# Decoder layer: scan block, cross-attention and routed experts

A Trainium2 kernel in raw Bass, and a series of changes to it. Each change is traced through the code, then its result is given.

The kernel treats tokens in batches of 256: `stage1` projects, scans and normalises a batch, `head` runs eight attention heads on it, and `route` selects experts; `expert` then applies each expert, and `finish` normalises and stores all tokens. Every piece of work is registered by `op` or `dma` with an engine, a list of waits and a rank. `order` simulates the engines and fixes one queue per engine, and `emit` turns the listed waits into semaphore waits. Most matrix products run as three products of split high and low parts into PSUM, where `PW` is `bank(4)` and `D0` carries the Q projections and those of V without its context rows. The bursts of `keep_warm` are matmuls whose results are never used; they have the highest ranks, so they fill the gaps in the tensor queue.

## The inputs

The reference program's inputs, by name, type and shape:

~~~text
x: float32 [16, 256, 256]
ctx_1024: float32 [16, 77, 256]
L0_attn_in_w: float32 [512, 256]
L0_attn_in_b: float32 [512]
L0_attn_conv_w: float32 [512, 1, 4]
L0_attn_conv_b: float32 [512]
L0_attn_xp_w: float32 [32, 512]
L0_attn_xp_b: float32 [32]
L0_attn_out_w: float32 [256, 16]
L0_attn_out_b: float32 [256]
L0_xattn_gamma_media: float32 [256]
L0_xattn_beta_media: float32 [256]
L0_xattn_gamma_lat: float32 [256]
L0_xattn_beta_lat: float32 [256]
L0_xattn_Wq: float32 [256, 1024]
L0_xattn_bq: float32 [1024]
L0_xattn_Wkv: float32 [256, 2048]
L0_xattn_bkv: float32 [2048]
L0_xattn_Wo: float32 [1024, 256]
L0_xattn_bo: float32 [256]
L0_ffn_expert_embeddings: float32 [8, 256]
L0_ffn_first_linear: float32 [8, 512, 256]
L0_ffn_second_linear: float32 [8, 256, 512]
~~~

## The kernel

This version passes the check below. Parts that the changes do not touch are left out, as marked.

~~~python
from contextlib import ExitStack
import concourse.bass as bass
from concourse import mybir
ACT = mybir.ActivationFunctionType
ALU = mybir.AluOpType
AX = mybir.AxisListType
F32 = mybir.dt.float32
F32R = mybir.dt.float32r
BF16 = mybir.dt.bfloat16
U32 = mybir.dt.uint32
H = 8
E = 8
NC = 77
NK = 333
NP = 334
ROW = 272
EPS = 1e-5
FAR = 65536.0
C_INB, C_CB, C_CW, C_XPB, C_BQ, C_BKV, C_GM, C_BM, C_GL, C_BL, C_E = 0, 4, 8, 24, 25, 33, 49, 51, 53, 55, 57
C_END = 73
K_ID, K_TRI, K_IOTA, K_BASE, K_TOK, K_DUMP = 0, 128, 256, 272, 288, 290
K_END = 294
RANK = dict(Q=-1.3, K=-1.3, q=-1.2, k=-1.2, V=-1.0, Vc=-1.0, v=-1.0, vc=-1.0, S=-0.6, m=-0.5, x=-0.5, r=-0.4,
            T0=0.0, T1=0.0, pt0=0.0, pt1=0.0, PV=0.3, o=0.3, W=0.6, s1=-4.0, s1x=8.0, rt=8.0, rtx=2.0,
            wt=0.0, wv=0.0, ws=0.0, wg=0.0, gs=1, kvl=1, xl=1, pc=1, fT=-0.55)
WARM0 = ["one"] * 4 + ["inw0.h", "inw0.l", "hp0.1", "z0.0.0", "z0.0.1", "z0.1.2", "z0.2.1", "z0.2.2", "z0.2.3",
         "th0.0", "g0.0", "th0.1", "g0.1", "gs0.0.l", "ea0", "tb0", "a0", "zb0", "bb0", "scan0", "yh0.0", "ys0.l",
         "y10", "n10.s0", "n10.s1", "n10.v", "n10.r", "n10.n", "n10.z0", "lt0.0", "lt0.1", "kv0.h"]
WARM1 = ["y2{}", "n4{}.s0", "n4{}.v", "n4{}.r", "n4{}.a1", "x2t{}.h", "lgc{}", "l8{}", "e{}", "oh1.1.{}", "pos{}",
         "v8{}", "sx{}", "sx{}", "sx{}", "sx{}", "sx{}", "sx{}", "sx{}", "sx{}", "sx{}", "sx{}", "sx{}", "sx{}", "sx{}", "sx{}", "sx{}", "sx{}", "sx{}", "ld.g0", "ie0", "fx0.0.h", "fx0.0.l"]
class Program:
    LAG = {"tensor": dict(tensor=200, scalar=197, vector=196, gpsimd=200, sync=100),
           "scalar": dict(tensor=300, scalar=150, vector=152, gpsimd=175, sync=100),
           "vector": dict(tensor=256, scalar=128, vector=127, gpsimd=155, sync=100),
           "gpsimd": dict(tensor=200, scalar=110, vector=58, gpsimd=88, sync=100),
           "sync": dict(tensor=100, scalar=100, vector=100, gpsimd=100, sync=100)}
    WAIT = dict(tensor=RANK["wt"], vector=RANK["wv"], scalar=RANK["ws"], gpsimd=RANK["wg"], sync=0.0)
    def __init__(self, nc, sem):
        self.nc = nc
        self.sem = sem
        self.ops = {}
        self.turns = {}
    def op(self, engine, name, waits, cost, rank, issue):
        assert name not in self.ops, name
        self.ops[name] = dict(engine=engine, name=name, waits=list(waits), cost=cost, rank=rank,
                              issue=issue, slot=None, late=0.0, move=0.0)
    def dma(self, engine, name, waits, slot, rank, issue, cost=470.0, kb=256):
        self.op(engine, name, waits, cost, rank, issue)
        self.ops[name].update(slot=slot, late=1900.0, move=kb * 1024 / 350.0)
    def order(self):
        for o in self.ops.values():
            o["waits"] = [w for w in o["waits"] if w is not None]
            for w in o["waits"]:
                assert w in self.ops, (o["name"], w)
        left = {n: len(set(o["waits"])) for n, o in self.ops.items()}
        after = {}
        for n, o in self.ops.items():
            for w in set(o["waits"]):
                after.setdefault(w, []).append(n)
        ready, end, moved = {}, {}, 0.0
        engines = sorted({o["engine"] for o in self.ops.values()})
        cand = {g: [] for g in engines}
        free = {g: 0.0 for g in engines}
        queue = {g: [] for g in engines}
        for n, o in self.ops.items():
            if not left[n]:
                ready[n] = 0.0
                cand[o["engine"]].append(n)
        todo = len(self.ops)
        while todo:
            best = None
            for g in engines:
                if cand[g]:
                    s = max(free[g], min(ready[n] for n in cand[g]))
                    if best is None or s < best[0]:
                        best = (s, g)
            assert best is not None, [n for n in left if left[n]][:20]
            s, g = best
            near = s + self.WAIT[g]
            n = min((n for n in cand[g] if ready[n] <= near), key=lambda n: (self.ops[n]["rank"], ready[n]))
            s = max(s, ready[n])
            cand[g].remove(n)
            o = self.ops[n]
            free[g] = s + o["cost"]
            end[n] = free[g]
            if o["slot"]:
                moved = max(moved, free[g] + 700.0) + o["move"]
                end[n] = moved + 1100.0
            queue[g].append(o)
            todo -= 1
            for m in after.get(n, ()):
                left[m] -= 1
                if not left[m]:
                    ready[m] = max(end[w] + self.LAG[self.ops[w]["engine"]][self.ops[m]["engine"]]
                                   for w in self.ops[m]["waits"])
                    cand[self.ops[m]["engine"]].append(m)
        self.planned = max(end.values())
        self.endt = end
        return queue
    def emit(self):
        queue = self.order()
        wanted = {w for o in self.ops.values() for w in o["waits"]}
        count, mark = {}, {}
        for g, ops in queue.items():
# ... lines 105 to 112 left out
        def run(g):
            def body(eng):
                seen = {}
                for o in queue.get(g, ()):
                    need = {}
                    for w in o["waits"]:
                        s, v = mark[w]
                        need[s] = max(v, need.get(s, 0))
                    for s, v in need.items():
                        if seen.get(s, 0) < v:
                            eng.wait_ge(sems[s], v)
                            seen[s] = v
                    last = o["issue"](eng)
                    if o["name"] in mark:
                        last.then_inc(sems[mark[o["name"]][0]], 16 if o["slot"] else 1)
            return body
        with self.nc.Block() as block:
# ... lines 130 to 134 left out
def decoder_layer(nc, x, xT, ctx_in, cols, consts, in_w, xp_w, out_w, Wq, Wkv, Wo, bo, w1, w2, out):
    NT = x.shape[0]
    RK = RANK
    NB = NT // 256
    CAP = NT // E
    CT = CAP // 128
    NI = NB * H
    SCALE = 128.0 ** -0.5
    xs = nc.dram_tensor("xs", [NT, ROW], F32, kind="Internal").ap()
    acc = nc.dram_tensor("acc", [NT + CAP, 256], F32, kind="Internal").ap()
    es = ExitStack()
    with es:
        sem = lambda name: es.enter_context(nc.semaphore(name))
        P = Program(nc, sem)
        op, dma = P.op, P.dma
        class Arena:
            def __init__(self, name, size, dt):
                self.t = es.enter_context(nc.sbuf_tensor(name, [128, size], dt))
                self.size, self.at = size, 0
            def take(self, *shape, at=None):
                n = 1
                for d in shape:
# ... lines 157 to 167 left out
        R = Arena("R", 37200, F32R)
        F = Arena("F", 14700, F32)
        WQ = [R.take(2, 1024) for _ in range(2)]
        r_wkv = R.at
        WKV = [R.take(2, 2048) for _ in range(2)]
        r_wo = R.at
        WO = [R.take(8, 256) for _ in range(2)]
        r_s1 = R.at
        INW = [R.take(2, 512) for _ in range(2)]
        XPW = [R.take(4, 80) for _ in range(2)]
        OW = R.take(256)
        XS = [R.take(2, 256) for _ in range(2)]
        GS = [R.take(4, 256) for _ in range(2)]
        YS = R.take(256)
        XT2 = [R.take(2, 256) for _ in range(2)]
        ES = R.take(2, 40)
        KV = [[R.take(2, NP) for _ in range(2)] for _ in range(2)]
        QS = [[R.take(256) for _ in range(2)] for _ in range(3)]
        KS = [[R.take(NP) for _ in range(2)] for _ in range(3)]
        VS = [[R.take(3, 256) for _ in range(2)] for _ in range(2)]
        PTS = [[R.take(768) for _ in range(2)] for _ in range(2)]
        OS = [[R.take(256) for _ in range(2)] for _ in range(2)]
        FW1 = [[R.take(2, 512, at=b + 1024 * k) for k in range(2)] for b in (r_s1, r_wkv)]
        FW2 = [[R.take(4, 256, at=b + 2048 + 1024 * k) for k in range(2)] for b in (r_s1, r_wkv)]
        FX = [[R.take(2, CAP, at=r_wkv + 4096 + 2048 * s + 2 * CAP * k) for k in range(2)] for s in range(2)]
        FI = [[R.take(4, CAP, at=b + 4 * CAP * k) for k in range(2)] for b in (0, r_wo)]
        CO = F.take(C_END)
        KO = F.take(K_END)
        BQS = F.take(H)
        HXB = F.take(1)
        MH = F.take(4)
        RUN = F.take(E)
        BO = F.take(256)
        f_s1 = F.at
        XTR = [F.take(2, 256) for _ in range(2)]
        XR = [F.take(2, 256) for _ in range(2)]
        HP = F.take(4, 259)
        Z = F.take(4, 256)
        ZP = F.take(256)
        TH = F.take(4, 256)
        A, TB, ZB, YF = [F.take(256) for _ in range(4)]
# ... lines 209 to 211 left out
        LT = F.take(2, 256)
        CR = F.take(256)
        CZ = F.take(256)
        CTX = F.take(2, NC)
# ... lines 216 to 218 left out
        PM = [F.take(2, NP) for _ in range(2)]
# ... lines 220 to 222 left out
        LGT = F.take(256)
        LG = F.take(2, 8)
        M8 = F.take(2, 8)
        IF = F.take(2, 2)
        DW = F.take(2, 4)
        GT = F.take(2)
        OH = F.take(2, 2, 8)
        V8 = F.take(2, 8)
        G8 = F.take(2, 8)
        PR = F.take(2, 2, 8)
        SL = F.take(2, 2)
        NM = F.take(2, 2)
        RS = F.take(2, 2)
# ... lines 236 to 239 left out
        STG = [F.take(1024, at=k) for k in (f_pm, f_x1b, f_z1)]
        INIT = F.take(CT, ROW, at=f_y2 - 4 * ROW)
        INIT_ALL = F.take(4 * ROW, at=f_y2 - 4 * ROW)
        XSL = [F.take(CT, ROW, at=f_s1 + 5400 + CT * ROW * s) for s in range(2)]
        YO = [F.take(CT, 256, at=f_s1 + 5400 + 2 * 1088 + CT * 256 * s) for s in range(2)]
        RW1 = [F.take(2, 512, at=f_s1 + 2048 * s) for s in range(2)]
        RW2 = [F.take(4, 256, at=f_s1 + 2048 * s + 1024) for s in range(2)]
        NCH = NT // 256
        AC = [F.take(2, 256, at=f_s1 + 512 * s) for s in range(NCH)]
        assert f_s1 + 5400 + 2 * 1088 + 2 * 1024 <= f_y2 and f_s1 + 512 * NCH <= f_y2
        I8 = es.enter_context(nc.sbuf_tensor("I8", [128, 2, 8], U32))
        IX = es.enter_context(nc.sbuf_tensor("IX", [128, 2, 4], U32))
        IE = es.enter_context(nc.sbuf_tensor("IE", [128, 2, 4], U32))
        TRI = es.enter_context(nc.sbuf_tensor("TRI", [128, 128], BF16))
        ONE = es.enter_context(nc.sbuf_tensor("ONE", [128, 128], BF16))
        OHB = es.enter_context(nc.sbuf_tensor("OHB", [128, 2, 8], BF16))
        PS = es.enter_context(nc.psum_tensor("PS", [128, 8 * 512], F32))
        bank = lambda k: PS[:, 512 * k:512 * (k + 1)]
        SA = [bank(0), bank(1)]
        PT = PS[:, 1024:1024 + 768]
        PO = PS[:, 1024 + 768:2048]
        PW = bank(4)
# ... lines 262 to 266 left out
        pc = lambda n: 150 + 2.1 * n
        def hi_lo(tag, raw, hi, lo, n, waits, rank, scale=1.0, free=(), lo_on="vector", rows=slice(0, 128)):
            op("scalar", tag + ".h", [*waits, *free], ac(n), rank,
               lambda e: e.activation(hi, raw, ACT.Copy, scale=scale))
            if lo_on == "gpsimd":
                op("gpsimd", tag + ".l", [tag + ".h", *waits, *free], pc(n), rank,
                   lambda e: e.tensor_tensor(lo, raw, hi.bitcast(F32), ALU.subtract))
                return
            op("vector", tag + ".l", [tag + ".h", *waits, *free], tc(n), rank,
               lambda e: e.scalar_tensor_tensor(lo, raw, scale, hi.bitcast(F32), ALU.mult, ALU.subtract))
        def split3(e, dst, w, xr, first, last):
            for n, (i, j) in enumerate(((0, 0), (0, 1), (1, 0))):
                r = e.matmul(dst, w[i], xr[j], start=first and n == 0, stop=last and n == 2,
                             skip_group_check=True)
            return r
# ... lines 282 to 310 left out
        STG_FREE = ["wv1.l", "wo1.l"]
        XPR = F.take(4, 32, at=f_y2)
        OWR = F.take(256, at=f_y2 + 128)
# ... lines 314 to 337 left out
        XPW_OK = ["xpw0.l", "xpw1.l", "xpw.s0", "xpw.s1"]
        OW_OK = ["ow0", "ow1", "ow.l", "ys.z"]
        op("gpsimd", "es.z", [], 100, -40, lambda e: e.memset(ES.bitcast(F32), 0.0))
        CE = CO[:, C_E:C_E + 16].rearrange("p (a b) -> p a b", a=2)
# ... lines 342 to 360 left out
        INIT_OK = "init.acc"
        def norm(tag, kind, src, dst, waits, rank, free=(), again=(), rows=128, tiles=2,
                 on=("vector", "scalar")):
            st, mv, rs, nr = stats[kind]
            r = slice(0, rows)
            ag = list(again)
            for t in range(tiles):
                op("vector", f"{tag}.s{t}", [*waits, *ag], 345, rank,
                   lambda e, t=t: e.bn_stats(st[r, t, :], src(t)))
                op("vector", f"{tag}.m{t}", [f"{tag}.s{t}", *ag], 80, rank,
# ... lines 371 to 379 left out
            for t in range(tiles):
                if on[t] == "scalar":
                    op("scalar", f"{tag}.a{t}", [f"{tag}.n", *free], 409, rank,
                       lambda e, t=t: e.activation(dst(t), src(t), ACT.Identity, bias=nr[r, t:t + 1],
                                                   scale=rs[r, t:t + 1]))
                    continue
                op("vector", f"{tag}.a{t}", [f"{tag}.r", *free], 330, rank,
                   lambda e, t=t: e.tensor_scalar(dst(t), src(t), mv[r, t, 0:1], rs[r, t:t + 1],
                                                  ALU.subtract, ALU.mult))
            return [f"{tag}.a{t}" for t in range(tiles)]
        d2_order, d2_end = [], {}
        def d2(name, ends):
            d2_end[name] = ends
        for k in range(0, NB + 1):
            n, r = k + 1, k - 1
            if n < NB:
                d2_order += [f"cT{n}", f"in{n}.0", f"in{n}.1"]
            if r >= 0:
                d2_order += [f"rT{r}", f"lg{r}", f"lgT{r}"]
            if n < NB:
                d2_order += [f"xp{n}"]
            if r >= 0:
                d2_order += [f"cum{r}"]
            if n < NB:
                d2_order += [f"out{n}", f"zT{n}"]
        d2_place = {n: k for k, n in enumerate(d2_order)}
        def d2_turn(name):
            k = d2_place.get(name, 0)
            return ("turn", d2_order[k - 1]) if k else None
        def stage1(b):
            s = b % 2
            aside = lambda k: "gpsimd" if b and RK[k] else "vector"
            rk = lambda f: 8 * (b - 1) + RK["s1"] + RK["s1x"] * f
            early = lambda *r: r[b] if b < 2 else rk(-0.5)
            p = b - 1
            parts = [(0, 4)] if b else [(0, 2), (2, 4)]
            tok = slice(256 * b, 256 * b + 256)
            B_in, B_xp, B_out, B_z, B_c = (([bank(0), bank(1)], bank(2), bank(3), D1, D0) if b == 0
                                           else ([D2, D2], D2, D2, D2, D2))
            dma("sync", f"ld.xt{b}", [pre(b - 2, "xl{}.l", b - 2)], f"ld.xt{s}", early(-99, -67),
                lambda e: e.dma_start(XTR[s], xT[:, tok].rearrange("(c p) n -> p c n", p=128)))
            dma("sync", f"ld.x{b}", [pre(b - 2, "y1{}", b - 2)], f"ld.x{s}", early(-66.5, -64.5),
                lambda e: e.dma_start(XR[s], x[tok, :].rearrange("(t p) n -> p t n", p=128)))
            hi_lo(f"xl{b}", XTR[s], XS[0], XS[1], 512, [f"ld.xt{b}"], rk(0), free=[pre(p, "in{}.1", p)],
                  lo_on=aside("xl"))
            zlast = []
            for j in range(2):
                def mm(e, j=j):
                    for m in (2 * j, 2 * j + 1):
                        for c in range(2):
                            w = [INW[k][:, c, 128 * m:128 * m + 128] for k in range(2)]
                            r = split3(e, B_in[j][:, 256 * (m % 2):256 * (m % 2) + 256], w,
                                       [XS[k][:, c, :] for k in range(2)], m % 2 == 0 and c == 0, c == 1)
                    return r
                op("tensor", f"in{b}.{j}", [f"xl{b}.l", f"inw{j}.l", d2_turn(f"in{b}.{j}")], 1320, rk(0.1 + 0.1 * j), mm)
                d2(f"in{b}.{j}", [f"hp{b}.{2 * j}", f"hp{b}.{2 * j + 1}"])
                for m in (2 * j, 2 * j + 1):
                    op("scalar", f"hp{b}.{m}", [f"in{b}.{j}", "ld.cols", pre(p, "z{}.{}.3", p, m)], 420,
                       rk(0.1 + 0.1 * j),
                       lambda e, m=m, j=j: e.activation(HP[:, m, 3:259], B_in[j][:, 256 * (m % 2):256 * (m % 2) + 256],
                                                   ACT.Identity, bias=CO[:, C_INB + m:C_INB + m + 1]))
                    cw = lambda k, m=m: CO[:, C_CW + 4 * m + k:C_CW + 4 * m + k + 1]
# ... lines 442 to 465 left out
            def xp(e):
                for m in range(4):
                    r = split3(e, B_xp[0:80, 0:256], [XPW[k][:, m, :] for k in range(2)],
                               [GS[k][:, m, :] for k in range(2)], m == 0, m == 3)
                return r
# ... lines 471 to 491 left out
            def mo(e):
                for t in range(2):
                    r = e.matmul(B_out[:, 256 * t:256 * t + 256], YS[0:96, 128 * t:128 * t + 128], OW[0:96, :],
                                 start=t == 0, stop=True, skip_group_check=True)
                return r
# ... lines 497 to 536 left out
            def zt(e):
                for c in range(2):
                    for t in range(2):
                        r = e.transpose(B_z[:, 256 * c + 128 * t:256 * c + 128 * t + 128],
                                        Z1[:, t, 128 * c:128 * c + 128], ident)
                return r
# ... lines 543 to 551 left out
            hi_lo(f"kv{b}", LT, KV[s][0][:, :, 0:256], KV[s][1][:, :, 0:256], 512,
                  [f"lt{b}.0", f"lt{b}.1"], rk(0.8), free=old, lo_on=aside("kvl"))
            dma("sync", f"ld.c{b}", [pre(p, "nc{}.a0", p)], "ld.c", early(-95, -64.8),
                lambda e: e.dma_start(CR[0:NC, :], ctx_in[b]), kb=77)
            n3 = norm(f"nc{b}", "c", lambda t: CR[0:NC, :], lambda t: CZ[0:NC, :], [f"ld.c{b}"], rk(0),
                      free=[pre(p, "cT{}", p)], again=[pre(p, "nc{}.a0", p)], rows=NC, tiles=1)
            def ct(e):
                for c in range(2):
                    r = e.transpose(B_c[:, NC * c:NC * c + NC], CZ[0:NC, 128 * c:128 * c + 128],
                                    KO[0:NC, K_ID:K_ID + NC])
                return r
            op("tensor", f"cT{b}", [*n3, "ld.consts", d2_turn(f"cT{b}")], 130, rk(0), ct)
            d2(f"cT{b}", [f"ct{b}.0", f"ct{b}.1"])
            for c in range(2):
                op("vector", f"ct{b}.{c}", [f"cT{b}", "ld.cols", pre(p, "kc{}.l", p)], 270, rk(0),
                   lambda e, c=c: e.tensor_scalar(CTX[:, c, :], B_c[:, NC * c:NC * c + NC],
                                                  CO[:, C_GM + c:C_GM + c + 1], CO[:, C_BM + c:C_BM + c + 1],
                                                  ALU.mult, ALU.add))
            hi_lo(f"kc{b}", CTX, KV[s][0][:, :, 256:NK], KV[s][1][:, :, 256:NK], 154,
                  [f"ct{b}.0", f"ct{b}.1"], rk(0.1), free=old)
        def head(b, h):
            i = 8 * b + h
            s, s2, half = b % 2, i % 2, h // 4
            kv = KV[s]
            Qb, Kb, Pb, Ob = QS[i % 3], KS[i % 3], PM[s2], OS[s2]
            pr = i // 2
            Vb = VS[pr % 2]
            ready = [f"kv{b}.l", f"kv.z0{s}", f"kv.z1{s}"]
            def proj(e, W, off, dst, n):
                for c in range(2):
                    r = split3(e, dst[:, 0:n], [W[k][:, c, off:off + 128] for k in range(2)],
                               [kv[k][:, c, 0:n] for k in range(2)], c == 0, c == 1)
                return r
            first = i % 2 == 0
            begin = (lambda *names: names) if i == 0 else (lambda *names: ())
            op("tensor", f"Q{i}", [*ready, *begin("ct0.0", "ct0.1"), f"wq{half}.l", pre(i - 1, "q{}.l", i - 1) if first else f"vl{pr}"],
               660, i + RK["Q"], lambda e: proj(e, WQ, 128 * h, D0, 256))
            op("scalar", f"q{i}.h", [f"Q{i}", "bqs", pre(i - 3, "S{}.1", i - 3)], 358, i + RK["q"],
               lambda e: e.activation(Qb[0], D0[:, 0:256], ACT.Identity, bias=BQS[:, h:h + 1]))
            op("vector", f"q{i}.l", [f"q{i}.h"], 400, i + RK["q"],
               lambda e: e.scalar_tensor_tensor(Qb[1], D0[:, 0:256], BQS[:, h:h + 1], Qb[0].bitcast(F32),
                                                ALU.add, ALU.subtract))
            op("tensor", f"K{i}", [*ready, *begin("lt0.0", "lt0.1"), f"kc{b}.l", f"wk{half}.l",
                                   pre(i - 1, "k{}.l", i - 1) if first else f"vcl{pr}"],
               850, i + RK["K"], lambda e: proj(e, WKV, 128 * h, D1, NP))
            bk = CO[:, C_BKV + h:C_BKV + h + 1]
            op("scalar", f"k{i}.h", [f"K{i}", pre(i - 3, "S{}.1", i - 3)], 424, i + RK["k"],
               lambda e: e.activation(Kb[0], D1[:, 0:NP], ACT.Identity, bias=bk))
            op("vector", f"k{i}.l", [f"k{i}.h"], 480, i + RK["k"],
               lambda e: e.scalar_tensor_tensor(Kb[1], D1[:, 0:NP], bk, Kb[0].bitcast(F32), ALU.add, ALU.subtract))
            if first:
                vo = 1024 + 128 * h
                def vproj(e, dst, a, m, one):
                    for c in range(2):
                        r = split3(e, dst, [kv[k][:, c, a:a + m] for k in range(2)],
                                   [WKV[k][:, c, vo:vo + 256] for k in range(2)], c == 0 and one, c == 1)
                    return r
                def v01(e):
                    vproj(e, D0[:, 0:256], 0, 128, True)
                    return vproj(e, D0[:, 256:512], 128, 128, False)
                vfree = pre(pr - 2, "PV{}", 2 * (pr - 2) + 1)
                op("tensor", f"V{pr}", [*ready, f"wv{half}.l", f"q{i}.l"], 1310, i + RK["V"], v01)
                op("scalar", f"vh{pr}", [f"V{pr}", vfree], 478, i + RK["v"],
                   lambda e: e.activation(Vb[0][:, 0:2, :], D0.rearrange("p (a b) -> p a b", a=2), ACT.Copy))
                op("vector", f"vl{pr}", [f"vh{pr}"], 600, i + RK["v"],
                   lambda e: e.tensor_tensor(Vb[1][:, 0:2, :], D0.rearrange("p (a b) -> p a b", a=2),
                                             Vb[0][:, 0:2, :].bitcast(F32), ALU.subtract))
                op("tensor", f"Vc{pr}", [*ready, f"kc{b}.l", f"wv{half}.l", f"k{i}.l"], 655, i + RK["Vc"],
                   lambda e: vproj(e, D1[0:NC, 0:256], 256, NC, True))
                op("scalar", f"vch{pr}", [f"Vc{pr}", vfree], 264, i + RK["vc"],
                   lambda e: e.activation(Vb[0][0:NC, 2, :], D1[0:NC, 0:256], ACT.Copy))
# ... lines 623 to 643 left out
            for u, (k0, k1, n, cost) in enumerate(((0, 2, 128, 440), (2, 3, NC, 220))):
                def tr(e, k0=k0, k1=k1, n=n):
                    for k in range(k0, k1):
                        for t in range(2):
                            r = e.transpose(PT[0:n, 256 * k + 128 * t:256 * k + 128 * t + 128],
                                            Pb[:, t, 128 * k:128 * k + n], ident)
                    return r
                c = slice(256 * k0, 256 * k1)
                op("tensor", f"T{i}.{u}", [f"p{i}.0", f"p{i}.1", pre(i - 1, "o{}.l" if u else "pt{}.0.l", i - 1),
                                          *begin(*(["y10"] if u else ["ea0", "tb0", "zb0", "bb0"]))],
                   cost, i + RK[f"T{u}"], tr)
                op("scalar", f"pt{i}.{u}.h", [f"T{i}.{u}", pre(i - 2, "PV{}", i - 2)], ac(256 * (k1 - k0)) - 42, i + RK[f"pt{u}"],
# ... lines 656 to 659 left out
            def pv(e):
                for k in range(3):
                    n = 128 if k < 2 else NC
                    c0 = 128 * (h % 2)
                    r = split3(e, PO, [Vb[j][0:n, k, c0:c0 + 128] for j in range(2)],
                               [Tb[j][0:n, 256 * k:256 * k + 256] for j in range(2)], k == 0, k == 2)
                return r
            op("tensor", f"PV{i}", [f"pt{i}.0.l", f"pt{i}.1.l", f"vl{pr}", f"vcl{pr}"], 980, i + RK["PV"], pv)
            bv = CO[:, C_BKV + 8 + h:C_BKV + 9 + h]
            op("scalar", f"o{i}.h", [f"PV{i}", pre(i - 2, "W{}", i - 2)], 358, i + RK["o"],
               lambda e: e.activation(Ob[0], PO, ACT.Identity, bias=bv))
            op("vector", f"o{i}.l", [f"o{i}.h"], 400, i + RK["o"],
               lambda e: e.scalar_tensor_tensor(Ob[1], PO, bv, Ob[0].bitcast(F32), ALU.add, ALU.subtract))
            def mw(e):
                for t in range(2):
                    r = split3(e, PW[:, 256 * t:256 * t + 256], [Ob[k][:, 128 * t:128 * t + 128] for k in range(2)],
                               [WO[k][:, h, :] for k in range(2)], h == 0 and t == 0, h == 7)
                return r
            op("tensor", f"W{i}", [f"o{i}.l", f"wo{half}.l", pre(b - 1, "y2{}", b - 1) if h == 0 else None,
                                    *begin(f"warm{len(WARM0) - 1}")],
               655, i + RK["W"], mw)
        def route(b):
            s, p = b % 2, b - 1
            X = X2E[s]
            rk = lambda f: 8 * b + RK["rt"] + RK["rtx"] * f
            free = [pre(b - 2, "st{}", b - 2)] + [pre(b - 2, "sc{}.{}", b - 2, k) for k in range(4)]
            if b < 2:
                free = [INIT_OK]
            op("vector", f"y2{b}", [f"W{8 * b + 7}", f"x1b{b}", pre(p, "n4{}.a1", p), pre(p, "n4{}.a0", p),
                                    "xpw0.l", "xpw1.l", "ow.l"], 600, rk(0) - 1,
               lambda e: e.tensor_tensor(Y2.rearrange("p t n -> p (t n)"), PW,
                                         X1B[b % 3].rearrange("p t n -> p (t n)"), ALU.add))
            n4 = norm(f"n4{b}", "d", lambda t: Y2[:, t, :], lambda t: X[:, t, 0:256], [f"y2{b}"], rk(0),
                      free=free, again=[pre(p, "n4{}.a0", p), pre(p, "n4{}.a1", p)])
            dma("sync", f"st{b}", n4, f"st{s}", rk(0), lambda e: e.dma_start(
                acc[256 * b:256 * b + 256, :].rearrange("(t p) n -> p t n", p=128), X[:, :, 0:256]))
            op("vector", f"id{b}", [*n4, *free, "ld.consts"], 80, rk(0),
               lambda e: e.tensor_scalar(X[:, :, 256], KO[:, K_TOK:K_TOK + 2], 256.0 * b, None, ALU.add))
            def rt(e):
                for c in range(2):
                    for t in range(2):
                        r = e.transpose(D2[:, 256 * c + 128 * t:256 * c + 128 * t + 128],
                                        X[:, t, 128 * c:128 * c + 128], ident)
                return r
            op("tensor", f"rT{b}", [*n4, d2_turn(f"rT{b}")], 450, rk(0.1), rt)
            d2(f"rT{b}", [f"x2t{b}.h", f"x2t{b}.l"])
            D2v = D2.rearrange("p (c n) -> p c n", c=2)
            hi_lo(f"x2t{b}", D2v, XT2[0], XT2[1], 512, [f"rT{b}"], rk(0.1), free=[pre(p, "lg{}", p)])
            def lg(e):
                for c in range(2):
                    for k in range(2):
                        r = e.matmul(D2[0:40, 0:256], ES[:, c, :], XT2[k][:, c, :],
                                     start=c == 0 and k == 0, stop=c == 1 and k == 1)
                return r
# ... lines 714 to 717 left out
            def lt(e):
                for t in range(2):
                    r = e.transpose(D2[:, 40 * t:40 * t + 40], LGT[0:40, 128 * t:128 * t + 128],
                                    KO[0:40, K_ID:K_ID + 40])
                return r
            op("tensor", f"lgT{b}", [f"lgc{b}", d2_turn(f"lgT{b}")], 100, rk(0.3), lt)
            d2(f"lgT{b}", [f"l7{b}", f"l8{b}"])
            v = lambda name, waits, issue, f=0.4, cost=90: op("vector", f"{name}{b}", waits, cost, rk(f), issue)
            n = lambda name: f"{name}{b}"
            o = lambda name: pre(p, "{}{}", name, p)
# ... lines 728 to 759 left out
            def cum(e):
                m = lambda dst, w, t, a, z: e.matmul(D2[:, 8 * dst:8 * dst + 8], w[:, :], OHB[:, t, :], start=a,
                                                     stop=z, skip_group_check=True)
                m(0, TRI, 0, True, True)
                m(1, ONE, 0, False, False)
                m(1, TRI, 1, False, True)
                m(2, ONE, 0, False, False)
                return m(2, ONE, 1, False, True)
# ... lines 768 to 794 left out
        QKV_DONE = [f"Q{lastq}", f"K{lastq}", f"V{lastq // 2}", f"Vc{lastq // 2}"]
        ROUTED = [f"sc{b}.{k}" for b in (NB - 2, NB - 1) for k in range(4)]
# ... lines 797 to 815 left out
            def ft(e):
                for c in range(2):
                    for t in range(CT):
                        r = e.transpose(SA[c][:, 128 * t:128 * t + 128], X[:, t, 128 * c:128 * c + 128], ident)
                return r
# ... lines 821 to 830 left out
                def up(e, m=m, pb=pb):
                    for c in range(2):
                        r = split3(e, pb, [W1[k][:, c, 128 * m:128 * m + 128] for k in range(2)],
                                   [FX[s][k][:, c, :] for k in range(2)], c == 0, c == 1)
                    return r
# ... lines 836 to 847 left out
                def down(e, t=t, pb=pb):
                    for m in range(4):
                        r = split3(e, pb, [IH[k][:, m, 128 * t:128 * t + 128] for k in range(2)],
                                   [W2[k][:, m, :] for k in range(2)], m == 0, m == 3)
                    return r
# ... lines 853 to 866 left out
        def finish():
            added = [f"sa{g}.{t}" for g in (E - 2, E - 1) for t in range(CT)]
            st, mv, rs, nr = tail_stats
            rk = 8 * NB + 8 * E + 40
            on = ("vector", "scalar", "gpsimd", "scalar")
            for n in range(NCH):
# ... lines 873 to 882 left out
                op("vector", f"f.v{n}", [f"f.m{2 * n + t}" for t in range(2)], 80, rk + n,
                   lambda e, c=c: e.tensor_scalar(rs[:, c], mv[:, c, 1], EPS, None, ALU.add))
                op("gpsimd", f"f.r{n}", [f"f.v{n}", "mh"], 640, rk + n,
                   lambda e, c=c: e.tensor_tensor(rs[:, c], rs[:, c], MH[:, 0:2], ALU.pow))
# ... lines 887 to 890 left out
                    g = on[k % 4]
                    a = AC[n][:, t, :]
                    if g == "scalar":
                        f = lambda e, a=a, k=k: e.activation(a, a, ACT.Identity, bias=nr[:, k:k + 1],
                                                             scale=rs[:, k:k + 1])
                    else:
                        f = lambda e, a=a, k=k: e.tensor_scalar(a, a, rs[:, k:k + 1], nr[:, k:k + 1],
                                                                ALU.mult, ALU.add)
                    op(g, f"f.o{k}", [f"f.n{n}"], 490, rk + n, f)
                dma("sync", f"st.o{n}", [f"f.o{2 * n + t}" for t in range(2)], "st.o", rk + n,
                    lambda e, n=n, rows=rows: e.dma_start(out[rows, :].rearrange("(t p) n -> p t n", p=128), AC[n]))
            op("sync", "end", [f"st.o{n}" for n in range(NCH)], 10, rk + 50, lambda e: None)
        def keep_warm(name, waits, dst, n, rank):
            def body(e):
                for _ in range(n):
                    r = e.matmul(dst[:, 0:128], ONE[:, :], ONE[:, :], start=True, stop=True)
                return r
            op("tensor", name, ["one", *waits], 56 * n, rank, body)
        for n, w in enumerate(WARM0):
            keep_warm(f"warm{n}", [w, pre(n - 1, "warm{}", n - 1)], PW, 8, 1e5 + n)
        for n, w in enumerate(WARM1):
            keep_warm(f"warm.r{n}", [f"o{NI - 1}.l", w.format(NB - 1)], bank(2), 8, 1e5 + n)
        for b in range(NB):
            stage1(b)
            for h in range(H):
                head(b, h)
            route(b)
        for g in range(E):
            expert(g)
        finish()
        for o in P.ops.values():
            flat = []
            for w in o["waits"]:
                flat += d2_end[w[1]] if isinstance(w, tuple) else [w]
            o["waits"] = flat
        P.sizes = (R.at, F.at)
        P.emit()
        return P
def layout(inputs):
    import numpy as np
    f = lambda n: np.asarray(inputs[n], dtype=np.float32)
    L = {}
# ... lines 933 to 956 left out
    k[:, K_IOTA:K_IOTA + 16] = np.tile(np.arange(8), 2)
    k[:, K_BASE:K_BASE + 16] = np.tile((cap * np.arange(8) - 1 - FAR) / FAR, 2)
# ... lines 959 to 972 left out
_INS = ["x", "xT", "ctx_in", "cols", "consts", "in_w", "xp_w", "out_w", "Wq", "Wkv", "Wo", "bo", "w1", "w2"]
def kernel(**inputs):
# ... lines 975 to 979 left out
    L = layout(inputs)
    arrays, args = {}, []
    for name in _INS:
        a = L[name]
        arrays[f"in_{name}_dram"] = a
        args.append(nc.dram_tensor(f"in_{name}_dram", a.shape, _mybir.dt.from_np(a.dtype), kind="ExternalInput").ap())
    nt = L["x"].shape[0]
    args.append(nc.dram_tensor("out_0_dram", [nt, 256], F32, kind="ExternalOutput").ap())
# ... lines 988 to 991 left out
~~~

## The check

Each version is built for the chip and then run in the instruction-level simulator with its race detector on. The run must end, and the outputs must be finite and agree with the reference within bounds. A version can fail by a data race (a PSUM bank conflict among them), a semaphore race, a deadlock, NaN or inf, wrong values, a read of memory that it has not written, or a refusal by the build. The simulator fills memory that was never written with NaN and refuses most reads of bytes that still belong to an earlier tile.

## Change 1, to the kernel above

~~~diff
--- before.py
+++ after.py
@@ -23,11 +23,6 @@
 RANK = dict(Q=-1.3, K=-1.3, q=-1.2, k=-1.2, V=-1.0, Vc=-1.0, v=-1.0, vc=-1.0, S=-0.6, m=-0.5, x=-0.5, r=-0.4,
             T0=0.0, T1=0.0, pt0=0.0, pt1=0.0, PV=0.3, o=0.3, W=0.6, s1=-4.0, s1x=8.0, rt=8.0, rtx=2.0,
             wt=0.0, wv=0.0, ws=0.0, wg=0.0, gs=1, kvl=1, xl=1, pc=1, fT=-0.55)
-WARM0 = ["one"] * 4 + ["inw0.h", "inw0.l", "hp0.1", "z0.0.0", "z0.0.1", "z0.1.2", "z0.2.1", "z0.2.2", "z0.2.3",
-         "th0.0", "g0.0", "th0.1", "g0.1", "gs0.0.l", "ea0", "tb0", "a0", "zb0", "bb0", "scan0", "yh0.0", "ys0.l",
-         "y10", "n10.s0", "n10.s1", "n10.v", "n10.r", "n10.n", "n10.z0", "lt0.0", "lt0.1", "kv0.h"]
-WARM1 = ["y2{}", "n4{}.s0", "n4{}.v", "n4{}.r", "n4{}.a1", "x2t{}.h", "lgc{}", "l8{}", "e{}", "oh1.1.{}", "pos{}",
-         "v8{}", "sx{}", "sx{}", "sx{}", "sx{}", "sx{}", "sx{}", "sx{}", "sx{}", "sx{}", "sx{}", "sx{}", "sx{}", "sx{}", "sx{}", "sx{}", "sx{}", "sx{}", "ld.g0", "ie0", "fx0.0.h", "fx0.0.l"]
 class Program:
     LAG = {"tensor": dict(tensor=200, scalar=197, vector=196, gpsimd=200, sync=100),
            "scalar": dict(tensor=300, scalar=150, vector=152, gpsimd=175, sync=100),
@@ -414,7 +409,7 @@
             p = b - 1
             parts = [(0, 4)] if b else [(0, 2), (2, 4)]
             tok = slice(256 * b, 256 * b + 256)
-            B_in, B_xp, B_out, B_z, B_c = (([bank(0), bank(1)], bank(2), bank(3), D1, D0) if b == 0
+            B_in, B_xp, B_out, B_z, B_c = (([bank(0), bank(1)], bank(2), bank(3), D1, PW) if b == 0
                                            else ([D2, D2], D2, D2, D2, D2))
             dma("sync", f"ld.xt{b}", [pre(b - 2, "xl{}.l", b - 2)], f"ld.xt{s}", early(-99, -67),
                 lambda e: e.dma_start(XTR[s], xT[:, tok].rearrange("(c p) n -> p c n", p=128)))
@@ -584,7 +579,7 @@
                 return r
             first = i % 2 == 0
             begin = (lambda *names: names) if i == 0 else (lambda *names: ())
-            op("tensor", f"Q{i}", [*ready, *begin("ct0.0", "ct0.1"), f"wq{half}.l", pre(i - 1, "q{}.l", i - 1) if first else f"vl{pr}"],
+            op("tensor", f"Q{i}", [*ready, f"wq{half}.l", pre(i - 1, "q{}.l", i - 1) if first else f"vl{pr}"],
                660, i + RK["Q"], lambda e: proj(e, WQ, 128 * h, D0, 256))
             op("scalar", f"q{i}.h", [f"Q{i}", "bqs", pre(i - 3, "S{}.1", i - 3)], 358, i + RK["q"],
                lambda e: e.activation(Qb[0], D0[:, 0:256], ACT.Identity, bias=BQS[:, h:h + 1]))
@@ -676,7 +671,7 @@
                                [WO[k][:, h, :] for k in range(2)], h == 0 and t == 0, h == 7)
                 return r
             op("tensor", f"W{i}", [f"o{i}.l", f"wo{half}.l", pre(b - 1, "y2{}", b - 1) if h == 0 else None,
-                                    *begin(f"warm{len(WARM0) - 1}")],
+                                    *begin("ct0.0", "ct0.1")],
                655, i + RK["W"], mw)
         def route(b):
             s, p = b % 2, b - 1
@@ -900,16 +895,6 @@
                 dma("sync", f"st.o{n}", [f"f.o{2 * n + t}" for t in range(2)], "st.o", rk + n,
                     lambda e, n=n, rows=rows: e.dma_start(out[rows, :].rearrange("(t p) n -> p t n", p=128), AC[n]))
             op("sync", "end", [f"st.o{n}" for n in range(NCH)], 10, rk + 50, lambda e: None)
-        def keep_warm(name, waits, dst, n, rank):
-            def body(e):
-                for _ in range(n):
-                    r = e.matmul(dst[:, 0:128], ONE[:, :], ONE[:, :], start=True, stop=True)
-                return r
-            op("tensor", name, ["one", *waits], 56 * n, rank, body)
-        for n, w in enumerate(WARM0):
-            keep_warm(f"warm{n}", [w, pre(n - 1, "warm{}", n - 1)], PW, 8, 1e5 + n)
-        for n, w in enumerate(WARM1):
-            keep_warm(f"warm.r{n}", [f"o{NI - 1}.l", w.format(NB - 1)], bank(2), 8, 1e5 + n)
         for b in range(NB):
             stage1(b)
             for h in range(H):
~~~

The change removes the `keep_warm` matmuls with their two lists, moves batch 0's `cT0` output from `D0` to `PW`, and transfers the wait on `ct0.0` and `ct0.1` from `Q0` to `W0`. Two things are to be checked: whether `W0` writes `PW` only after both `ct0` reads of it, and whether `Q0` finds `D0` free without its former wait.

`cT0` now writes columns 0 to 153 of `PW` by two transposes of 77 columns, and `ct0.0` and `ct0.1` read them on the vector engine. For `i == 0` the wait list of `W0` contains `*begin("ct0.0", "ct0.1")`, and `emit` waits for the larger count of each semaphore that the listed names need. `W0` therefore writes after both reads. Its first matmul has the start flag from `h == 0 and t == 0`, so nothing that `cT0` left is added in.

`Q0` writes `D0[:, 0:256]`. The tuple for batch 0 is now `bank(0)`, `bank(1)`, `bank(2)`, `bank(3)`, `D1` and `PW`, and the removed `WARM0` bursts had `PW` as destination. The dropped wait guarded a read that has left `D0`. The operands are still guarded: `proj` takes columns 0:256 of `kv`, covered by `kv0.l`, while `kc0` fills 256:NK, for which `K0` waits by `kc0.l`. Behind `Q0`, `V0` waits for `q0.l` and `Q1` for `vl0`, so each write of `D0` follows its readers.

Verdict: it passes the check.

Result: the version passed the check.

## Change 2, to the kernel above

~~~diff
--- before.py
+++ after.py
@@ -414,7 +414,7 @@
             p = b - 1
             parts = [(0, 4)] if b else [(0, 2), (2, 4)]
             tok = slice(256 * b, 256 * b + 256)
-            B_in, B_xp, B_out, B_z, B_c = (([bank(0), bank(1)], bank(2), bank(3), D1, D0) if b == 0
+            B_in, B_xp, B_out, B_z, B_c = (([bank(0), bank(1)], bank(2), bank(3), D1, PW) if b == 0
                                            else ([D2, D2], D2, D2, D2, D2))
             dma("sync", f"ld.xt{b}", [pre(b - 2, "xl{}.l", b - 2)], f"ld.xt{s}", early(-99, -67),
                 lambda e: e.dma_start(XTR[s], xT[:, tok].rearrange("(c p) n -> p c n", p=128)))
~~~

The change moves the output of `cT0` for batch 0 from `D0` to `PW` and leaves every wait as it was. Two things are to be checked: whether no `WARM0` burst writes `PW` between `cT0` and the reads by `ct0.0` and `ct0.1`, and whether `W0` writes `PW` only after those reads.

Each `WARM0` burst issues eight matmuls into `PW[:, 0:128]` and waits for `one`, its own list entry and the burst before it. No entry is `ct0.0` or `ct0.1`. `cT0` now writes columns 0 to 153 of the same bank, which the vector engine reads as 0:77 and 77:154. `cT0` needs only `nc0.a0` and `ld.consts`, so it is queued while batch 0's stage 1 still feeds the bursts, the last of which needs `kv0.h`. Rank `1e5 + n` lets a ready burst fill any gap, so bursts come behind `cT0`.

When `cT0` ends, the vector engine's wait is met and `ct0.0` starts reading; a burst behind `cT0` can write with no wait on that read. The Trainium skill's page "PSUM — Partial Sum Buffer" makes two engines on one bank and quadrant a collision, and here columns 0 to 127 are overwritten as well.

The second place holds: `Q0` waits for both reads, and `W0` follows it through `q0.l`, `V0`, `vl0`, `PV0` and `o0.l`. The unordered burst alone is a data race on `PW`.

Verdict: it fails with a data race.

Result: the version failed with a data race.

~~~text
PsumBankConflict: PSUM bank conflict (core 0): DVE READ(PS) and the earlier PE WRITE(PS) both use PSUM bank 4, partitions 0-31, and nothing orders them: the earlier instruction is PE instruction #82 and engine DVE is only synchronized with PE instructions through #74. Two engines may not access one 2048-byte PSUM bank within the same 32-partition quadrant at the same time, reads included and whether or not their bytes overlap (here partitions 0-127 on PE and 0-127 on DVE): the bank is one single-ported RAM per partition and the hardware does not arbitrate. On trn2 the NEFF runs to completion and NRT reports TRAINIUM_NC_ERROR_TYPE_PSUM_COLLISION (NRT_EXEC_COMPLETED_WITH_ERR, code 1004), a colliding read can return corrupted data and a colliding Activation or DVE write is mostly dropped; measured for every pairing of a PE write, an Activation read or write and a DVE read or write in one block, clean across quadrants and across banks. Order the two with a semaphore wait, or put them on different banks. (neuron-cc's scheduler fences such pairs, in a pass concourse does not run; Tile serializes the accesses to each PSUM bank.)
[cut]
~~~

## Change 3, to the kernel above

This one passes the check and is taken as given; a later change starts from it.

~~~diff
--- before.py
+++ after.py
@@ -27,7 +27,7 @@
          "th0.0", "g0.0", "th0.1", "g0.1", "gs0.0.l", "ea0", "tb0", "a0", "zb0", "bb0", "scan0", "yh0.0", "ys0.l",
          "y10", "n10.s0", "n10.s1", "n10.v", "n10.r", "n10.n", "n10.z0", "lt0.0", "lt0.1", "kv0.h"]
 WARM1 = ["y2{}", "n4{}.s0", "n4{}.v", "n4{}.r", "n4{}.a1", "x2t{}.h", "lgc{}", "l8{}", "e{}", "oh1.1.{}", "pos{}",
-         "v8{}", "sx{}", "sx{}", "sx{}", "sx{}", "sx{}", "sx{}", "sx{}", "sx{}", "sx{}", "sx{}", "sx{}", "sx{}", "sx{}", "sx{}", "sx{}", "sx{}", "sx{}", "ld.g0", "ie0", "fx0.0.h", "fx0.0.l"]
+         "v8{}", "sx{}", "sx{}", "sx{}", "sx{}", "sx{}", "sx{}", "sx{}", "sx{}", "sx{}", "ld.g0", "ie0", "fx0.0.h", "fx0.0.l"]
 class Program:
     LAG = {"tensor": dict(tensor=200, scalar=197, vector=196, gpsimd=200, sync=100),
            "scalar": dict(tensor=300, scalar=150, vector=152, gpsimd=175, sync=100),
~~~

## Change 4, on top of change 3

This one passes the check and is taken as given; later changes start from it.

~~~diff
--- before.py
+++ after.py
@@ -414,7 +414,7 @@
             p = b - 1
             parts = [(0, 4)] if b else [(0, 2), (2, 4)]
             tok = slice(256 * b, 256 * b + 256)
-            B_in, B_xp, B_out, B_z, B_c = (([bank(0), bank(1)], bank(2), bank(3), D1, D0) if b == 0
+            B_in, B_xp, B_out, B_z, B_c = (([bank(0), bank(1)], bank(2), bank(3), D1, PW) if b == 0
                                            else ([D2, D2], D2, D2, D2, D2))
             dma("sync", f"ld.xt{b}", [pre(b - 2, "xl{}.l", b - 2)], f"ld.xt{s}", early(-99, -67),
                 lambda e: e.dma_start(XTR[s], xT[:, tok].rearrange("(c p) n -> p c n", p=128)))
@@ -584,7 +584,7 @@
                 return r
             first = i % 2 == 0
             begin = (lambda *names: names) if i == 0 else (lambda *names: ())
-            op("tensor", f"Q{i}", [*ready, *begin("ct0.0", "ct0.1"), f"wq{half}.l", pre(i - 1, "q{}.l", i - 1) if first else f"vl{pr}"],
+            op("tensor", f"Q{i}", [*ready, *begin(f"warm{len(WARM0) - 1}"), f"wq{half}.l", pre(i - 1, "q{}.l", i - 1) if first else f"vl{pr}"],
                660, i + RK["Q"], lambda e: proj(e, WQ, 128 * h, D0, 256))
             op("scalar", f"q{i}.h", [f"Q{i}", "bqs", pre(i - 3, "S{}.1", i - 3)], 358, i + RK["q"],
                lambda e: e.activation(Qb[0], D0[:, 0:256], ACT.Identity, bias=BQS[:, h:h + 1]))
@@ -676,7 +676,7 @@
                                [WO[k][:, h, :] for k in range(2)], h == 0 and t == 0, h == 7)
                 return r
             op("tensor", f"W{i}", [f"o{i}.l", f"wo{half}.l", pre(b - 1, "y2{}", b - 1) if h == 0 else None,
-                                    *begin(f"warm{len(WARM0) - 1}")],
+                                    *begin("ct0.0", "ct0.1")],
                655, i + RK["W"], mw)
         def route(b):
             s, p = b % 2, b - 1
@@ -907,9 +907,9 @@
                 return r
             op("tensor", name, ["one", *waits], 56 * n, rank, body)
         for n, w in enumerate(WARM0):
-            keep_warm(f"warm{n}", [w, pre(n - 1, "warm{}", n - 1)], PW, 8, 1e5 + n)
+            keep_warm(f"warm{n}", [w], D0, 16, 1e5 + n)
         for n, w in enumerate(WARM1):
-            keep_warm(f"warm.r{n}", [f"o{NI - 1}.l", w.format(NB - 1)], bank(2), 8, 1e5 + n)
+            keep_warm(f"warm.r{n}", [f"o{NI - 1}.l", w.format(NB - 1)], bank(2), 16, 1e5 + n)
         for b in range(NB):
             stage1(b)
             for h in range(H):
~~~

## Change 5, on top of change 4

~~~diff
--- before.py
+++ after.py
@@ -23,7 +23,7 @@
 RANK = dict(Q=-1.3, K=-1.3, q=-1.2, k=-1.2, V=-1.0, Vc=-1.0, v=-1.0, vc=-1.0, S=-0.6, m=-0.5, x=-0.5, r=-0.4,
             T0=0.0, T1=0.0, pt0=0.0, pt1=0.0, PV=0.3, o=0.3, W=0.6, s1=-4.0, s1x=8.0, rt=8.0, rtx=2.0,
             wt=0.0, wv=0.0, ws=0.0, wg=0.0, gs=1, kvl=1, xl=1, pc=1, fT=-0.55)
-WARM0 = ["one"] * 4 + ["inw0.h", "inw0.l", "hp0.1", "z0.0.0", "z0.0.1", "z0.1.2", "z0.2.1", "z0.2.2", "z0.2.3",
+WARM0 = ["one"] * 4 + ["ld.inw0", "inw0.h", "inw0.l", "hp0.1", "z0.0.0", "z0.0.1", "z0.1.2", "z0.2.1", "z0.2.2", "z0.2.3",
          "th0.0", "g0.0", "th0.1", "g0.1", "gs0.0.l", "ea0", "tb0", "a0", "zb0", "bb0", "scan0", "yh0.0", "ys0.l",
          "y10", "n10.s0", "n10.s1", "n10.v", "n10.r", "n10.n", "n10.z0", "lt0.0", "lt0.1", "kv0.h"]
 WARM1 = ["y2{}", "n4{}.s0", "n4{}.v", "n4{}.r", "n4{}.a1", "x2t{}.h", "lgc{}", "l8{}", "e{}", "oh1.1.{}", "pos{}",
@@ -584,7 +584,7 @@
                 return r
             first = i % 2 == 0
             begin = (lambda *names: names) if i == 0 else (lambda *names: ())
-            op("tensor", f"Q{i}", [*ready, *begin(f"warm{len(WARM0) - 1}"), f"wq{half}.l", pre(i - 1, "q{}.l", i - 1) if first else f"vl{pr}"],
+            op("tensor", f"Q{i}", [*ready, *begin("ct0.0", "ct0.1"), f"wq{half}.l", pre(i - 1, "q{}.l", i - 1) if first else f"vl{pr}"],
                660, i + RK["Q"], lambda e: proj(e, WQ, 128 * h, D0, 256))
             op("scalar", f"q{i}.h", [f"Q{i}", "bqs", pre(i - 3, "S{}.1", i - 3)], 358, i + RK["q"],
                lambda e: e.activation(Qb[0], D0[:, 0:256], ACT.Identity, bias=BQS[:, h:h + 1]))
~~~

The change adds `ld.inw0` to `WARM0` and makes `Q0` wait for `ct0.0` and `ct0.1` in place of the last `WARM0` burst. Two things are to be checked: whether `ld.inw0` names a registered operation, and whether no `WARM0` burst writes `D0` between `Q0` and the reads by `q0.h` and `q0.l`, or during a later use of that bank.

`ld.inw0` adds one entry, whose name `assert w in self.ops` tests in `order`. What follows needs only the entries that the list already had, so this place does not decide.

Every `WARM0` burst writes `D0[:, 0:128]`, and the bursts are unchained. `Q0` now lists `ct0.0` and `ct0.1`, `W0` lists the same two, and neither names a burst. A burst takes 16 × 56 = 896 ns in the plan, so the nine entries from `n10.s0` to `kv0.h` ask for 8064 ns of tensor time. On the path from `kv0.h` to `Q0` lies one vector operation, `kv0.l`. Bursts are still pending when `Q0` becomes ready, and rank -1.3 beats `1e5 + n`, so `Q0` is queued ahead of them.

`q0.h` waits for `Q0` and `bqs` and then reads `D0[:, 0:256]` on the scalar engine. The bursts behind `Q0` find their entries finished and write the same bank at that time. The Trainium skill's page "PSUM — Partial Sum Buffer" counts this as a collision, and the `start=True` matmuls also replace the first 128 columns of the query.

Verdict: it fails with a data race.

Result: the version failed with a data race.

~~~text
PsumBankConflict: PSUM bank conflict (core 0): Activation READ(PS) and the earlier PE WRITE(PS) both use PSUM bank 5, partitions 0-31, and nothing orders them: the earlier instruction is PE instruction #623 and engine Activation is only synchronized with PE instructions through #604. Two engines may not access one 2048-byte PSUM bank within the same 32-partition quadrant at the same time, reads included and whether or not their bytes overlap (here partitions 0-127 on PE and 0-127 on Activation): the bank is one single-ported RAM per partition and the hardware does not arbitrate. On trn2 the NEFF runs to completion and NRT reports TRAINIUM_NC_ERROR_TYPE_PSUM_COLLISION (NRT_EXEC_COMPLETED_WITH_ERR, code 1004), a colliding read can return corrupted data and a colliding Activation or DVE write is mostly dropped; measured for every pairing of a PE write, an Activation read or write and a DVE read or write in one block, clean across quadrants and across banks. Order the two with a semaphore wait, or put them on different banks. (neuron-cc's scheduler fences such pairs, in a pass concourse does not run; Tile serializes the accesses to each PSUM bank.)
[cut]
~~~
